# A change to a kernel

A Trainium2 kernel in raw Bass. Each change is traced through the code before it is run; then its result is given, and at the end why.

## The inputs

The reference program's inputs, by name, type and shape:

~~~text
L0_attn_x: float32 [2, 2048, 256]
L0_attn_norm_w: float32 [256]
L0_attn_in_proj_w: float32 [1024, 256]
L0_attn_conv_w: float32 [512, 4]
L0_attn_conv_b: float32 [512]
L0_attn_x_proj_w: float32 [48, 512]
L0_attn_dt_proj_w: float32 [512, 16]
L0_attn_dt_proj_b: float32 [512]
L0_attn_A_log: float32 [512, 16]
L0_attn_D: float32 [512]
L0_attn_out_proj_w: float32 [256, 512]
L0_ffn_w1_w: float32 [1024, 256]
L0_ffn_w1_s: float32 [1024]
L0_ffn_w2_w: float32 [1024, 256]
L0_ffn_w2_s: float32 [1024]
L0_ffn_h1_w: float32 [1024, 1024]
L0_ffn_h1_s: float32 [1024]
L0_ffn_h2_w: float32 [1024, 1024]
L0_ffn_h2_s: float32 [1024]
L0_ffn_w3_w: float32 [256, 1024]
L0_ffn_w3_s: float32 [256]
~~~

## The kernel

This version passes the check below. Parts that the changes do not touch are left out, as marked.

~~~python
from contextlib import ExitStack
import concourse.bass as bass
from concourse import mybir
ALU = mybir.AluOpType
ACT = mybir.ActivationFunctionType
AX = mybir.AxisListType
F32 = mybir.dt.float32
F32R = mybir.dt.float32r
I32 = mybir.dt.int32
P = 128
T = 256
TT = T // P
# ... lines 13 to 15 left out
class Steps:
    def __init__(self, sem, names):
        self.sem, self.names = sem, list(names)
        self.per_chunk = len(self.names)
    def at(self, chunk, name):
        return chunk * self.per_chunk + (2 * self.per_chunk + self.names.index(name) + 1)
    def piece(self, chunk, index):
        return chunk * (16 * self.per_chunk) + index * 16 + (2 * self.per_chunk + 1) * 16
def build(nc, x, in_proj, x_proj, dt_proj, out_proj, w1, w2, h1, h2, w3, cols, w3_s, out):
    B, L, DM = x.shape
    R, DI = dt_proj.shape
    N = (x_proj.shape[1] - R) // 2
    HID = w1.shape[1]
    CONV = 4
    DT, KM, HM = DI // P, DM // P, HID // P
    CHUNKS = B * L // T
    PER_SEQ = L // T
    assert B == 2 and PER_SEQ % 2 == 0 and N % 2 == 0 and (DT, KM, HM, TT) == (4, 2, 8, 2) and DM == T
    at, col_at = 0, {}
# ... lines 35 to 39 left out
    x_in = x.rearrange("b (c t p) d -> (b c) p t d", t=TT, p=P)
    x_out = out.rearrange("b (c t p) d -> (b c) p t d", t=TT, p=P)
    ctx = ExitStack()
    with ctx:
# ... lines 44 to 47 left out
        def sem(name):
            return ctx.enter_context(nc.semaphore(name))
# ... lines 50 to 62 left out
        A = sb("A", [P, DT * N])
        ident = sb("ident", [P, P])
        ones = sb("ones", [P, 1])
        xh = sb("xh", [P, TT, DM])
# ... lines 67 to 74 left out
        hn = e_sp[:, 0:2, :]
        hT = e_sp[:, 2:4, :]
        dtx = xdbl[AT_DT:AT_DT + R, :]
        all_stats = sb("stats", [P, 3, TT, 6])
        hstat, tstat, fstat = (all_stats[:, i, :, :] for i in range(3))
        moments = sb("moments", [P, 3, TT, 2])
        hmv, tmv, fmv = (moments[:, i, :, :] for i in range(3))
        hsm = sb("hsm", [P, 12, TT])
        LOADS, PER_LOAD = 8, N // 8
# ... lines 84 to 88 left out
        CONSTS = (-1.0, -0.5, 1.5, LN_EPS, RMS_EPS)
        consts = sb("consts", [P, len(CONSTS), TT])
        minus_one, minus_half, three_halves, ln_eps, rms_eps = (consts[:, i, :] for i in range(len(CONSTS)))
# ... lines 92 to 99 left out
        xf_hi = sb("xf_hi", [P, KM, T], F32R)
# ... lines 101 to 103 left out
        xf_lo = sb("xf_lo", [P, KM, T], F32R)
        xfT_hi, xfT_lo = xf_hi[:, :, :], xf_lo[:, :, :]
        mr = [sb(f"mr{i}", [P, 2, TT]) for i in range(2)]
# ... lines 107 to 110 left out
        STAGES = [(w, src, k) for w, src, n in ((w_1, w1, KM), (w_2, w2, KM), (w_h1, h1, HM), (w_h2, h2, HM))
# ... lines 112 to 117 left out
        dA = [pb(f"dA{i}", [P, 2, T]) for i in range(2)]
        sT = [pb(f"sT{i}", [P, DI]) for i in range(TT)]
        hP = [pb(f"hP{i}", [P, 2, T]) for i in range(2)]
        fP = [pb(f"fP{i}", [P, 2, T]) for i in range(2)]
# ... lines 122 to 129 stand in the diff
        acc_vec = Steps(sem("acc_vec"), [f"y{t}_{n}" for n in range(N) for t in range(TT)])
        tail_vec = Steps(sem("tail_vec"),
# ... lines 132 to 139 stand in the diff
        tail_act = Steps(sem("tail_act"),
                         ["o_base", "o_norm", "xf", "xf_hi"] + [f"a{m}" for m in range(HM)]
                         + ["silu1", "silu0", "hi0_1", "hi0_0"] + [f"h1_{m}" for m in range(HM - 1)]
                         + ["gelu1_0", f"h1_{HM - 1}", "hi1_0", "gelu1_1", "hi1_1"])
        end_act = Steps(sem("end_act"), [f"h2_{m}" for m in range(HM - 1)]
                        + ["gelu2_0", f"h2_{HM - 1}", "hi2_0", "gelu2_1", "hi2_1", "w3", "norm"])
        head_pe = Steps(sem("head_pe"), ["hT", "z0", "z1", "u0", "u1", "xp", "cT", "d0", "d1"])
        turn_pe = Steps(sem("turn_pe"), [f"t{t}_{n}" for n in range(N) for t in range(TT)])
        tail_pe = Steps(sem("tail_pe"),
                        ["yT0", "yT1", "out", "xfT"] + [f"a{i}" for i in range(HM // 2)] + [f"b{i}" for i in B_ORDER]
                        + [f"h1_{m}" for m in range(HM)])
# ... lines 151 to 157 stand in the diff
        scan_pool = Steps(sem("scan_pool"), [f"{k}{n}" for n in range(N) for k in ("product", "dBu")])
        tail_pool = Steps(sem("tail_pool"), ["x1", "lo0_1", "lo0_0"])
        end_pool = Steps(sem("end_pool"), ["lo1_0", "lo1_1", "lo2_0", "lo2_1", "out", "sum"])
        xh_in = Steps(sem("xh_in"), ["dma"] * 15 + ["landed"])
        xt_in = Steps(sem("xt_in"), ["dma"] * 15 + ["landed"])
        b_stored = Steps(sem("b_stored"), ["dma"] * 15 + ["landed"])
        b_in = [Steps(sem(f"b_in{i}"), range(LOADS // 2)) for i in range(2)]
        out_stored = Steps(sem("out_stored"), ["dma"] * 15 + ["landed"])
        tail_piece_in = Steps(sem("tail_piece_in"), range(TAIL_PIECES))
        tail_piece_used = Steps(sem("tail_piece_used"), range(TAIL_PIECES))
        end_piece_in = Steps(sem("end_piece_in"), range(END_PIECES))
        end_piece_used = Steps(sem("end_piece_used"), range(END_PIECES))
# ... lines 170 to 186 left out
        def start(eng, *steps):
            for s in steps:
                eng.sem_inc(s.sem, 2 * s.per_chunk)
        def iterate(engine, body):
            body(-1, 1, head=True, prepare=True)
            body(0, 0, scan=True, head=True)
            body(1, 1, scan=True, head=True, tail=True)
            with engine.Fori(0, CHUNKS // 2 - 2) as j:
                body(j * 2 + 2, 0, scan=True, head=True, tail=True, end=True,
                     seq_start=(j * 2 == PER_SEQ - 2), j=j)
                body(j * 2 + 3, 1, scan=True, head=True, tail=True, end=True,
                     head_seq_start=(j * 2 == PER_SEQ - 4))
            body(CHUNKS - 2, 0, scan=True, head=True, tail=True, end=True)
            body(CHUNKS - 1, 1, scan=True, tail=True, end=True)
# ... lines 201 to 206 stand in the diff
            return [s for s in range(len(STAGES))
                    if (c, hs) == ((-1, (20, 22, 27, 29)[s]) if s < 4 else (0, 1 + (s - 4) * 8 // 5))]
        def slot(par, n):
            return (n + par) % 3
# ... lines 211 to 221 left out
        def last_reader(c, use, tail=True, end=True):
            def reader(c, name):
                if name[:2] == "yT":
                    return tail_vec, c - 1, f"yz{name[2]}"
                if name == "out":
                    return tail_vec, c - 1, "o_add"
                if name == "xfT":
                    return tail_vec, c - 1, "xf_lo"
# ... lines 230 to 246 left out
        def _(sp):
            start(sp, xh_in, xt_in, out_stored, tail_piece_in, end_piece_in)
            sp.sem_inc(tail_piece_in.sem, 30 * TAIL_PIECES)
            sp.sem_inc(end_piece_in.sem, 30 * END_PIECES)
            sp.dma_start(xh[:, :, :], x_in[0]).then_inc(xh_in.sem, 16)
# ... lines 252 to 261 left out
            def load_stage(s):
                w, src, k = STAGES[s]
                if s >= 3:
                    sp.wait_ge(stage_counted, s - 2)
                rows = src.rearrange("(k p) n -> p k n", p=P)
# ... lines 267 to 272 stand in the diff
            def tiles_of(layer):
                return layer.rearrange("(q k p) (m n) -> m q p k n", k=2, p=P, n=P)
            pairs = HM // 2
# ... lines 276 to 281 stand in the diff
                if end:
                    with sp.If(some_lo[0] != 0):
                        with sp.Fori(0, HM) as m:
                            for q in range(pairs):
                                sp.wait_ge(tail_piece_used.sem, tail_piece_used.at(c - 2, TAIL_PIECES - 1))
                                sp.wait_ge(end_piece_used.sem, end_piece_used.at(c - 2, 0) - 1 + q + m * pairs)
                                sp.dma_start(piece, tiles_of(h2)[m, q]).then_inc(end_piece_in.sem, 16)
# ... lines 289 to 296 left out
                if tail:
                    with sp.If(some_lo[0] != 0):
# ... lines 299 to 302 left out
                        for half in (1, 0):
                            with sp.Fori(0, HM // 2) as m:
                                sp.wait_ge(tail_piece_used.sem,
                                           tail_piece_used.at(c - 1, HM + (1 - half) * HM // 2) - 1 + m)
                                sp.dma_start(piece, tiles_of(w2)[half * HM // 2 + m, 0]).then_inc(tail_piece_in.sem, 16)
# ... lines 308 to 310 left out
                                           tail_piece_used.at(c - 1, 2 * HM) - 1 + q + m * pairs)
                                sp.dma_start(piece, tiles_of(h1)[m, q]).then_inc(tail_piece_in.sem, 16)
                    with sp.Else():
                        sp.nop()
# ... lines 315 to 334 stand in the diff
                pool.memset(consts[:, i, :], v).then_inc(carry_clear, 1)
            pool.wait_ge(carry_clear, 2 + len(CONSTS))
            pool.memset(w_x[:, :, :], 0.0).then_inc(gaps_clear, 1)
# ... lines 338 to 342 left out
            def root(steps, c, names, w, g, s, r):
                w_, h_, g_, s_, sw_, n_, r_ = names
                pool.wait_ge(steps.sem, steps.at(c, w_))
                pool.tensor_tensor(r, w, minus_half, ALU.mult).then_inc(steps.sem, 1)
                pool.tensor_tensor(g, w, minus_half, ALU.pow).then_inc(steps.sem, 1)
                pool.wait_ge(steps.sem, steps.at(c, g_))
                pool.tensor_tensor(s, g, g, ALU.mult).then_inc(steps.sem, 1)
                pool.wait_ge(steps.sem, steps.at(c, s_))
                pool.tensor_tensor(s, s, r, ALU.mult).then_inc(steps.sem, 1)
                pool.wait_ge(steps.sem, steps.at(c, sw_))
                pool.tensor_tensor(s, s, three_halves, ALU.add).then_inc(steps.sem, 1)
                pool.wait_ge(steps.sem, steps.at(c, n_))
                pool.tensor_tensor(r, s, g, ALU.mult).then_inc(steps.sem, 1)
                pool.wait_ge(steps.sem, steps.at(c, r_))
            def normal(steps, c, mark, mv, sm, row):
                w, g, s, m = (sm[:, i, :] for i in range(row + 2, row + 6))
                names = [mark + k for k in ROOT]
                pool.tensor_tensor(m, mv[:, :, 0], minus_one, ALU.mult).then_inc(steps.sem, 1)
                pool.tensor_tensor(w, mv[:, :, 1], ln_eps, ALU.add).then_inc(steps.sem, 1)
                root(steps, c, names[1:8], w, g, s, sm[:, row, :])
                pool.tensor_tensor(sm[:, row + 1, :], m, sm[:, row, :], ALU.mult).then_inc(steps.sem, 1)
            def front(c, par, n):
# ... lines 365 to 374 left out
                pool.tensor_tensor(s[:, :, :], X[par][:, :, :], row[:, None, :].broadcast_to([P, DT, T]),
                                   ALU.mult).then_inc(scan_pool.sem, 1)
                pool.wait_ge(scan_pool.sem, scan_pool.at(c, f"product{n}"))
                pool.tensor_tensor(s[:, :, 0], s[:, :, 0], carried[:, n, :], ALU.add).then_inc(scan_pool.sem, 1)
            def carry_in(c, half, first):
                rows = slice(half * N // 2, (half + 1) * N // 2)
                def clear():
                    pool.wait_ge(head_act.sem, head_act.at(c, "first_decay"))
                    pool.wait_ge(carry_act.sem, carry_act.at(c - 1, f"h{(half + 1) * N // 2 - 1}"))
                    pool.wait_ge(scan_pool.sem, scan_pool.at(c - 1, f"dBu{(half + 1) * N // 2 - 1}"))
                    none = zeros[:, None, :].broadcast_to([P, N // 2, DT])
                    pool.tensor_tensor(carried[:, rows, :], none, none, ALU.add).then_inc(carry_pool.sem, 1)
                def decayed():
                    pool.wait_ge(head_act.sem, head_act.at(c, "first_decay"))
                    pool.wait_ge(carry_act.sem, carry_act.at(c - 1, f"h{(half + 1) * N // 2 - 1}"))
                    pool.wait_ge(scan_pool.sem, scan_pool.at(c - 1, f"dBu{(half + 1) * N // 2 - 1}"))
                    pool.tensor_tensor(carried[:, rows, :], carry[:, rows, :], first_decay[:, rows, :],
                                       ALU.mult).then_inc(carry_pool.sem, 1)
                if isinstance(first, bool):
# ... lines 394 to 397 left out
                else:
                    with pool.If(first):
                        clear()
# ... lines 401 to 426 stand in the diff
                    pool.wait_ge(A_made, 2)
                    pool.tensor_tensor(first_decay[:, :, :], A[:, :].rearrange("p (d n) -> p n d", n=N),
                                       delta[hp][:, None, :, 0].broadcast_to([P, N, DT]),
                                       ALU.mult).then_inc(head_pool.sem, 1)
                    pool.tensor_tensor(X[hp][:, :, :], delta[hp][:, :, :], uc[hp][:, :, :],
                                       ALU.mult).then_inc(head_pool.sem, 1)
# ... lines 433 to 438 left out
            def tail_step(f, fp, hs):
                if hs in (5, 8):
                    s, row = ("o", 0) if hs == 5 else ("x", 6)
                    pool.wait_ge(tail_vec.sem, tail_vec.at(f, f"{s}_aggr"))
                    normal(tail_ln, f, f"{s}_", tmv, tsm, row)
                if hs == 7:
                    pool.wait_ge(tail_act.sem, tail_act.at(f, "o_norm"))
                    pool.wait_ge(out_stored.sem, out_stored.at(f - 2, "landed"))
                    pool.tensor_tensor(x1[fp][:, :, :], xt[:, :, :], o[:, :, :], ALU.add).then_inc(tail_pool.sem, 1)
                if hs == 20:
                    low_part(tail_act, f, "hi0_1", 1).then_inc(tail_pool.sem, 1)
                if hs == 22:
                    low_part(tail_act, f, "hi0_0", 0).then_inc(tail_pool.sem, 1)
            def end_step(g, gp, hs):
                if hs in (0, 1):
                    low_part(tail_act, g, f"hi1_{hs}", hs).then_inc(end_pool.sem, 1)
                if hs in (12, 13):
                    low_part(end_act, g, f"hi2_{hs - 12}", hs - 12).then_inc(end_pool.sem, 1)
                if hs == 16:
                    pool.wait_ge(end_act.sem, end_act.at(g, "w3"))
                    pool.wait_ge(late_in, 16 * LATE)
                    pool.tensor_tensor(o[:, :, :], o[:, :, :], s_3[:, None, :].broadcast_to([P, TT, DM]),
                                       ALU.mult).then_inc(end_pool.sem, 1)
                if hs == 18:
                    pool.wait_ge(end_vec.sem, end_vec.at(g, "aggr"))
                    normal(end_ln, g, "", fmv, fsm, 0)
                if hs == 20:
                    pool.wait_ge(end_act.sem, end_act.at(g, "norm"))
                    pool.tensor_tensor(x1[gp][:, :, :], x1[gp][:, :, :], o[:, :, :], ALU.add).then_inc(end_pool.sem, 1)
            def body(c, par, scan=False, head=False, tail=False, end=False, prepare=False,
                     seq_start=None, head_seq_start=None, j=None):
                for hs in range(HALVES):
# ... lines 471 to 479 left out
                    if end and hs not in (1, 13):
                        end_step(c - 2, par, hs)
                    if tail and hs not in (5, 7):
# ... lines 483 to 490 stand in the diff
            start(pe, head_pe, turn_pe, tail_pe, end_pe, tail_piece_used, end_piece_used)
            pe.wait_ge(ident_made, 3)
            pe.wait_ge(small_in, 16 * SMALL)
# ... lines 494 to 498 left out
            def split_products(dst, w, cols_, hi, lo, ks, used, landed, chunk, piece, second=None):
# ... lines 500 to 502 left out
                for j, i in enumerate(ks if piece is None else range(len(ks))):
# ... lines 504 to 508 left out
                    else:
                        if i % 2 == 0:
                            pe.wait_ge(landed.sem, landed.piece(chunk, piece + i // 2))
# ... lines 512 to 520 left out
            def turn(c, par, n, t):
                if t == 0:
                    pe.wait_ge(scan_vec.sem, scan_vec.at(c, f"d23_{n}"))
                if n > 0:
                    pe.wait_ge(acc_vec.sem, acc_vec.at(c, f"y{t}_{n - 1}"))
                else:
                    pe.wait_ge(acc_vec.sem, acc_vec.at(c - 1, f"y{t}_{N - 1}"))
                for d in range(DT):
                    mm = pe.transpose(sT[t][:, d * P:(d + 1) * P], S[slot(par, n)][:, d, t * P:(t + 1) * P],
# ... lines 530 to 547 stand in the diff
                        m = (2 * q + d + DT) % (2 * DT)
                        mm = products(hP[(q + 1) % 2][:, d, :], lambda k: w_in[:, k, m * P:(m + 1) * P],
                                      lambda k: hT[:, k, :], KM)
                    mm.then_inc(head_pe.sem, 1)
                if hs == 20:
                    pe.wait_ge(head_act.sem, head_act.at(h, "silu1"))
                    products(hP[1][0:XC, 0, :], lambda k: w_x[:, k, :], lambda k: uc[hp][:, k, :],
                             DT).then_inc(head_pe.sem, 1)
                if hs == 22:
                    pe.wait_ge(head_act.sem, head_act.at(h, "dtx"))
                    for t in range(TT):
                        mm = pe.transpose(hP[1][:, 1, t * XC:(t + 1) * XC], xdbl[:, t * P:(t + 1) * P],
                                          ident[0:XC, 0:XC])
                    mm.then_inc(head_pe.sem, 1)
                    for q in range(2):
                        if q == 1:
                            pe.wait_ge(head_act.sem, head_act.at(h, "ct"))
                        for d in range(2):
                            m = 2 * q + d
                            mm = pe.matmul(hP[q][:, d, :], w_dt[:, m * P:(m + 1) * P], dtx, start=True, stop=True)
                        mm.then_inc(head_pe.sem, 1)
            def branch(f, fp, which, i, stream):
                name = f"{'ab'[which]}{i}"
                if name == "a0":
                    pe.wait_ge(tail_vec.sem, tail_vec.at(f, "xf_lo"))
# ... lines 573 to 679 left out
            def body(c, par, scan=False, head=False, tail=False, end=False, prepare=False,
                     seq_start=None, head_seq_start=None, j=None):
                for hs in range(HALVES):
# ... lines 683 to 693 left out
                    if head:
# ... lines 695 to 702 left out
                        mm.then_inc(stage_counted, 1)
                    if isinstance(c, int) and c == 1 and hs == 0:
                        pe.wait_ge(flag_set, 2)
                        some_lo[0] = pe.value_load(some_inexact[0:1, 0:1], min_val=0, max_val=1)
# ... lines 707 to 713 stand in the diff
            act.preload_act_table_set(LN_EXP)
            act.activation(A[:, :], c_("A_log", 0, DT * N), ACT.Exp).then_inc(A_made, 1)
            act.wait_ge(A_made, 1)
            act.mul(A[:, :], A[:, :], -1.0).then_inc(A_made, 1)
            act.wait_ge(A_made, 2)
            def round_stage(s):
# ... lines 720 to 722 left out
                act.copy(w[:, k:k + n, :], staging[s % 3].rearrange("p (k n) -> p k n", k=n)).then_inc(stage_hi, 1)
            def front(c, par, n, half):
# ... lines 725 to 727 left out
                if n >= 1:
                    act.wait_ge(scan_vec.sem, scan_vec.at(c, f"{read}{n - 1}"))
                else:
                    act.wait_ge(scan_vec.sem, scan_vec.at(c - 1, f"{read}{N - 1}"))
                for i in range(2):
                    d = 2 * half + i
                    a = act.activation(dA[half][:, i, 1:], delta[par][:, d, 1:], ACT.Exp,
                                       scale=A[:, d * N + n:d * N + n + 1])
                a.then_inc(decay_act.sem, 1)
            def keep(c, par, n):
                act.wait_ge(scan_vec.sem, scan_vec.at(c, f"d23_{n}"))
                act.copy(carry[:, n, :], S[slot(par, n)][:, :, T - 1]).then_inc(carry_act.sem, 1)
# ... lines 740 to 744 left out
            def load_B(h, hp, q):
                if q == 0:
                    act.wait_ge(b_stored.sem, b_stored.at(h, "landed"))
                last = (q + 1) * PER_LOAD - 1 - 2 * PER_LOAD
                if last >= 0:
                    act.wait_ge(scan_pool.sem, scan_pool.at(h, f"dBu{last}"))
                else:
                    act.wait_ge(scan_pool.sem, scan_pool.at(h - 1, f"dBu{N + last}"))
                row = b_rows[hp, q * PER_LOAD * T:(q + 1) * PER_LOAD * T]
                act.dma_start(Bs[:, q % 2, :, :].rearrange("p n t -> p (n t)"),
                              row.partition_broadcast(P)).then_inc(b_in[q % 2].sem, 16)
            def normed(dst, src, sm, r):
                for t in range(TT):
                    a = act.activation(dst[:, t, :], src[:, t, :], ACT.Identity,
                                       scale=sm[:, r, t:t + 1], bias=sm[:, r + 1, t:t + 1])
                return a
            def halo(h, first):
                ahead, last = u_ext[:, :, 0:CONV - 1], u_ext[:, :, T:T + CONV - 1]
                def clear():
                    act.wait_ge(carry_clear, 2)
                    act.wait_ge(head_vec.sem, head_vec.at(h - 1, "tap2"))
                    act.copy(ahead, zeros[:, :, None].broadcast_to([P, DT, CONV - 1])).then_inc(head_act.sem, 1)
                def shift():
                    act.wait_ge(head_vec.sem, head_vec.at(h - 1, "tap2"))
                    act.copy(ahead, last).then_inc(head_act.sem, 1)
                if isinstance(first, bool):
                    if first:
                        clear()
                    else:
                        shift()
                else:
                    with act.If(first):
# ... lines 777 to 804 stand in the diff
                        a = act.activation(u, u, ACT.Identity,
                                           scale=c_("conv_w", d * CONV + CONV - 1), bias=c_("conv_b", d))
                    a.then_inc(head_act.sem, 1)
                if hs == 21:
                    act.wait_ge(head_pe.sem, head_pe.at(h, "xp"))
                    act.wait_ge(head_pe.sem, head_pe.at(h - 1, "cT"))
                    act.wait_ge(b_stored.sem, b_stored.at(h - 1, "landed"))
                    act.copy(xdbl[:, :], hP[1][0:XC, 0, :]).then_inc(head_act.sem, 1)
                if hs == 22:
                    store_B(h, hp)
                if hs == 22:
                    act.wait_ge(head_pe.sem, head_pe.at(h, "cT"))
                    act.wait_ge(acc_vec.sem, acc_vec.at(h - 2, f"y{TT - 1}_{N - 1}"))
                    act.copy(CT[hp][:, :, :], hP[1][:, 1, 0:TT * XC].rearrange("p (t n) -> p t n", t=TT)[:, :, AT_C:XC])\
                       .then_inc(head_act.sem, 1)
                if hs in (23, 24):
                    q = hs - 23
                    act.wait_ge(head_pe.sem, head_pe.at(h, f"d{q}"))
                    for i in range(2):
                        d = 2 * q + i
                        act.activation(delta[hp][:, d, :], hP[q][:, i, :], ACT.Relu, bias=c_("dt_b", d))
                        a = act.activation(hP[q][:, i, :], hP[q][:, i, :], ACT.Abs, bias=c_("dt_b", d))
                    a.then_inc(head_act.sem, 1)
                if hs == 24:
                    act.wait_ge(head_act.sem, head_act.at(h, "v1"))
                    for q in range(2):
                        a = act.activation(hP[q][:, :, :], hP[q][:, :, :], ACT.Exp, scale=-1.0)
                    a.then_inc(head_act.sem, 1)
                if hs in (24, 28):
                    load_B(h, hp, (hs - 24) // 4)
                if hs == 29:
                    act.wait_ge(head_pool.sem, head_pool.at(h, "first_rate"))
                    act.activation(first_decay[:, :, :], first_decay[:, :, :], ACT.Exp).then_inc(head_act.sem, 1)
                if hs == 26:
                    act.wait_ge(head_vec.sem, head_vec.at(h, "res"))
                    for q in range(2):
                        a = act.activation(hP[q][:, :, :], hP[q][:, :, :], ACT.Ln, bias=1.0)
                    a.then_inc(head_act.sem, 1)
            def silus(h, hp, f, fp, head, tail):
                if tail:
                    act.wait_ge(tail_act.sem, tail_act.at(f, f"a{HM - 1}"))
                    for i in (1, 0):
                        half = slice(i * HM // 2, (i + 1) * HM // 2)
                        act.activation(Rw[:, half, :], Rw[:, half, :], ACT.Silu).then_inc(tail_act.sem, 1)
                if head:
                    act.wait_ge(head_vec.sem, head_vec.at(h, "tap2"))
                    for q in range(2):
                        act.activation(uc[hp][:, 2 * q:2 * q + 2, :], hP[(q + 1) % 2][:, :, :],
                                       ACT.Silu).then_inc(head_act.sem, 1)
                    act.wait_ge(head_act.sem, head_act.at(h, "z1"))
                    act.activation(z[hp][:, :, :], z[hp][:, :, :], ACT.Silu).then_inc(head_act.sem, 1)
                act.preload_act_table_set(LN_EXP)
            def tail_step(f, fp, hs):
# ... lines 858 to 863 stand in the diff
                    normed(o, o, tsm, 0).then_inc(tail_act.sem, 1)
                if hs == 10:
                    act.wait_ge(tail_ln.sem, tail_ln.at(f, "x_nmr"))
                    normed(o, x1[fp], tsm, 6).then_inc(tail_act.sem, 1)
                if hs == 14:
                    act.wait_ge(tail_pe.sem, tail_pe.at(f, "xfT"))
                    act.copy(xfT_hi, ring(1 - fp, "xfT")[:, :, :]).then_inc(tail_act.sem, 1)
                if hs in (16, 17):
                    if hs == 16:
                        act.wait_ge(end_pool.sem, end_pool.at(f - 1, "lo2_1"))
                    for i in (2 * hs - 32, 2 * hs - 31):
                        act.wait_ge(tail_pe.sem, tail_pe.at(f, f"a{i}"))
                        for t in range(2):
                            m = 2 * i + t
                            act.activation(Rw[:, m, :], ring(1 - fp, f"a{i}")[:, t, :], ACT.Copy,
                                           scale=c_("w1_s", m)).then_inc(tail_act.sem, 1)
                if hs in (20, 22):
# ... lines 881 to 884 left out
                    act.wait_ge(tail_vec.sem, tail_vec.at(f, f"b{(half + 1) * HM // 2 - 1}"))
                    act.copy(Ghi[:, rows, :], Rw[:, rows, :]).then_inc(tail_act.sem, 1)
                if 25 <= hs < 32:
                    m = hs - 25
                    if m == 0:
                        act.wait_ge(tail_pool.sem, tail_pool.at(f, "lo0_0"))
# ... lines 891 to 902 left out
            def end_step(g, gp, hs):
# ... lines 904 to 925 left out
                if hs == 15:
                    act.wait_ge(end_pe.sem, end_pe.at(g, "w3"))
                    act.copy(o[:, :, :], ring(gp, "w3")[:, :, :]).then_inc(end_act.sem, 1)
                if hs == 19:
                    act.wait_ge(end_ln.sem, end_ln.at(g, "nmr"))
                    normed(o, o, fsm, 0).then_inc(end_act.sem, 1)
            def body(c, par, scan=False, head=False, tail=False, end=False, prepare=False,
                     seq_start=None, head_seq_start=None, j=None):
                for hs in range(HALVES):
# ... lines 935 to 943 left out
                    if head and hs >= HALVES - 2:
                        front(c + 1, 1 - par, 0, hs % 2)
                    if end:
                        end_step(c - 2, par, hs)
                    if tail:
# ... lines 949 to 962 stand in the diff
            def mark_stage(s):
                w, src, k = STAGES[s]
                n = SC // src.shape[1]
# ... lines 966 to 968 left out
            def stats(steps, c, names, src, stat, mv):
                for t in range(TT):
                    a = dve.bn_stats(stat[:, t, :], src[:, t, :])
                a.then_inc(steps.sem, 1)
                dve.wait_ge(steps.sem, steps.at(c, names[0]))
                dve.memset(gate[:, :], 0.0)
                for t in range(TT):
                    a = dve.bn_aggr(mv[:, t, :], stat[:, t, :])
                a.then_inc(steps.sem, 1)
            def back(c, par, n, half):
                s = S[slot(par, n)]
                if half == 0:
                    dve.wait_ge(scan_pool.sem, scan_pool.at(c, f"dBu{n}"))
                dve.wait_ge(decay_act.sem, decay_act.at(c, f"{('e01_', 'e23_')[half]}{n}"))
                pair = s[:, 2 * half:2 * half + 2, :].rearrange("p d t -> p (d t)")
                a = dve.tensor_tensor_scan(pair, dA[half][:, :, :].rearrange("p d t -> p (d t)"), pair, 0.0,
                                           ALU.mult, ALU.add)
                a.then_inc(scan_vec.sem, 1)
            def gather(c, par, n, t):
                dve.wait_ge(turn_pe.sem, turn_pe.at(c, f"t{t}_{n}"))
                y, w = acc[:, t, :], CT[par][:, t, n:n + 1]
                if n == 0:
                    dve.wait_ge(head_act.sem, head_act.at(c, "ct"))
                    dve.wait_ge(tail_pe.sem, tail_pe.at(c - 1, "yT1"))
                    a = dve.tensor_scalar(y, sT[t][:, :], w, None, ALU.mult)
                else:
# ... lines 995 to 1006 stand in the diff
                        dve.wait_ge(head_vec.sem, head_vec.at(h, f"tap{k - 1}"))
                    for d in range(DT):
                        u = hP[(d // 2 + 1) % 2][:, d % 2, :]
                        a = dve.scalar_tensor_tensor(u, u_ext[:, d, k:k + T], c_("conv_w", d * CONV + k), u,
                                                     ALU.mult, ALU.add)
                    a.then_inc(head_vec.sem, 1)
                if hs == 25:
                    dve.wait_ge(head_act.sem, head_act.at(h, "e"))
                    for q in range(2):
                        a = dve.tensor_scalar(X[hp][:, 2 * q:2 * q + 2, :], hP[q][:, :, :], 1.0, -1.0, ALU.add, ALU.add)
                    a.then_inc(head_vec.sem, 1)
                    dve.wait_ge(head_vec.sem, head_vec.at(h, "t1"))
                    for q in range(2):
                        a = dve.tensor_tensor(X[hp][:, 2 * q:2 * q + 2, :], hP[q][:, :, :],
                                              X[hp][:, 2 * q:2 * q + 2, :], ALU.subtract)
                    a.then_inc(head_vec.sem, 1)
                if hs == 27:
                    dve.wait_ge(head_act.sem, head_act.at(h, "l"))
                    for q in range(2):
                        a = dve.tensor_tensor(hP[q][:, :, :], hP[q][:, :, :], X[hp][:, 2 * q:2 * q + 2, :], ALU.add)
                    a.then_inc(head_vec.sem, 1)
                    dve.wait_ge(head_vec.sem, head_vec.at(h, "log1p"))
# ... lines 1029 to 1031 left out
                    a.then_inc(head_vec.sem, 1)
# ... lines 1033 to 1036 left out
            def tail_step(f, fp, hs, head):
# ... lines 1038 to 1058 left out
                if hs in (19, 21):
                    for i in B_ORDER[hs - 19:hs - 17]:
                        dve.wait_ge(tail_act.sem, tail_act.at(f, f"silu{2 * i // (HM // 2)}"))
                        dve.wait_ge(tail_pe.sem, tail_pe.at(f, f"b{i}"))
                        for t in range(2):
                            m = 2 * i + t
                            dve.scalar_tensor_tensor(Rw[:, m, :], ring(1 - fp, f"b{i}")[:, t, :], c_("w2_s", m),
                                                     Rw[:, m, :], ALU.mult, ALU.mult).then_inc(tail_vec.sem, 1)
            def end_step(g, gp, hs):
                if hs == 17:
                    dve.wait_ge(end_pool.sem, end_pool.at(g, "out"))
                    stats(end_vec, g, ("stats", "aggr"), o, fstat, fmv)
            def body(c, par, scan=False, head=False, tail=False, end=False, prepare=False,
                     seq_start=None, head_seq_start=None, j=None):
                for hs in range(HALVES):
# ... lines 1074 to 1088 left out
                        split_input(c - 1, 1 - par)
                    if end:
                        end_step(c - 2, par, hs)
                    if tail:
# ... lines 1093 to 1098 stand in the diff
                        mark_stage(s)
                    if isinstance(c, int) and c == 0 and hs == HALVES - 1:
                        dve.wait_ge(stage_counted, len(STAGES))
                        dve.tensor_reduce(inexact[:, 0:1], counts, AX.X, ALU.add).then_inc(flag_set, 1)
# ... lines 1103 to 1108 stand in the diff
    import concourse.bacc as _bacc
    from concourse import mybir as _mybir
    from concourse.bass_utils import run_bass_kernel_spmd as _run
    p = 128
    a = {k: _np.asarray(v) for k, v in inputs.items()}
    A, F = "L0_attn_", "L0_ffn_"
    def tiles(v):
        return v.reshape(v.shape[0] // p, p, -1).transpose(1, 0, 2).reshape(p, -1)
    arrays = {
# ... lines 1118 to 1120 left out
        "w1": a[F + "w1_w"].T, "w2": a[F + "w2_w"].T,
        "h1": a[F + "h1_w"].T, "h2": a[F + "h2_w"].T, "w3": a[F + "w3_w"].T,
        "cols": _np.concatenate([tiles(a[k]) for k in (
            A + "conv_w", A + "conv_b", A + "dt_proj_b", A + "D", A + "A_log", A + "norm_w",
# ... lines 1125 to 1135 left out
~~~

## The check

Each version is built for the chip and then run in the instruction-level simulator with its race detector on. The run must end, and the outputs must be finite and agree with the reference within bounds. A version can fail by a data race, a semaphore race, a deadlock, NaN or inf, wrong values, a read of memory that it has not written, or a refusal by the build. The simulator fills memory that was never written with NaN and refuses most reads of bytes that still belong to an earlier tile.

## Change 1, to the kernel above

~~~diff
--- before.py
+++ after.py
@@ -122,8 +122,9 @@
         def c_(name, i, n=1):
             return col[:, col_at[name] + i:col_at[name] + i + n]
         B_ORDER = [(i + HM // 4) % (HM // 2) for i in range(HM // 2)]
+        ahead_vec = Steps(sem("ahead_vec"), ["x_stats", "x_aggr"])
         head_vec = Steps(sem("head_vec"),
-                         ["x_stats", "x_aggr", "tap0", "tap1", "tap2",
+                         ["hT", "tap0", "tap1", "tap2",
                           "t1", "res", "log1p", "delta"])
         scan_vec = Steps(sem("scan_vec"),
                          [f"{k}{n}" for n in range(N) for k in ("d01_", "d23_")])
@@ -132,8 +133,9 @@
                          ["y_d0", "y_d1", "yz0", "yz1", "o_add", "o_stats", "o_aggr", "x_stats", "x_aggr", "xf_lo"] + [f"b{m}" for i in B_ORDER for m in (2 * i, 2 * i + 1)])
         end_vec = Steps(sem("end_vec"),
                         ["stats", "aggr"])
+        ahead_act = Steps(sem("ahead_act"), ["hn"])
         head_act = Steps(sem("head_act"),
-                         ["hn", "hT", "halo", "z0", "z1", "u0", "u1", "cbase", "silu0", "silu1",
+                         ["halo", "z0", "z1", "u0", "u1", "cbase", "silu0", "silu1",
                           "zs", "dtx", "ct", "v0", "v1", "e", "l", "first_decay"])
         decay_act = Steps(sem("decay_act"), [f"{k}{n}" for n in range(N) for k in ("e01_", "e23_")])
         carry_act = Steps(sem("carry_act"), [f"h{n}" for n in range(N)])
@@ -151,7 +153,8 @@
         end_pe = Steps(sem("end_pe"), [f"h2_{m}" for m in range(HM)] + ["w3"])
         head_pool = Steps(sem("head_pool"), ["first_rate", "X"])
         ROOT = ["minus", "w", "h", "g", "s", "sw", "n", "r", "nmr"]
-        head_ln = Steps(sem("head_ln"), ROOT + ["q1", "q2", "w2", "h2", "g2", "s2", "sw2", "n2", "r2", "r12", "nmr12", "mr"])
+        ahead_ln = Steps(sem("ahead_ln"), ROOT + ["q1", "q2", "w2", "h2", "g2", "s2", "sw2", "n2", "r2", "r12", "nmr12"])
+        mr_pool = Steps(sem("mr_pool"), ["mr"])
         tail_ln = Steps(sem("tail_ln"), [f"{s}_{k}" for s in "ox" for k in ROOT])
         end_ln = Steps(sem("end_ln"), ROOT)
         carry_pool = Steps(sem("carry_pool"), ["low", "high"])
@@ -201,6 +204,8 @@
             body(CHUNKS, 0, tail=True, end=True)
             body(CHUNKS + 1, 1, end=True)
         HALVES = 2 * N
+        def another(c):
+            return not (isinstance(c, int) and c + 2 >= CHUNKS)
         def stages_at(c, hs):
             if not isinstance(c, int) or c > 0:
                 return []
@@ -267,6 +272,9 @@
                 n = SC // src.shape[1]
                 sp.dma_start(staging[s % 3].rearrange("p (k n) -> p k n", k=n), rows[:, k:k + n, :])\
                   .then_inc(stage_in[s % 3], 16)
+            def load_row(h):
+                sp.wait_ge(ahead_act.sem, ahead_act.at(h - 1, "hn"))
+                sp.dma_start(xh[:, :, :], x_in[h]).then_inc(xh_in.sem, 16)
             for s in range(3):
                 load_stage(s)
             some_lo = [None]
@@ -276,6 +284,8 @@
             piece = w_piece[:, :].rearrange("p (k n) -> p k n", k=2)
             def body(c, par, scan=False, head=False, tail=False, end=False, prepare=False,
                      seq_start=None, head_seq_start=None, j=None):
+                if head and another(c) and not (isinstance(c, int) and c == 0):
+                    load_row(c + 2)
                 if isinstance(c, int) and c == 1:
                     sp.wait_ge(flag_set, 2)
                     some_lo[0] = sp.value_load(some_inexact[0:1, 0:1], min_val=0, max_val=1)
@@ -315,20 +325,19 @@
                 if end:
                     sp.wait_ge(end_pool.sem, end_pool.at(c - 2, "sum"))
                     sp.dma_start(x_out[c - 2], x1[par][:, :, :]).then_inc(out_stored.sem, 16)
-                if head and not (isinstance(c, int) and c + 2 >= CHUNKS):
-                    sp.wait_ge(head_act.sem, head_act.at(c + 1, "hn"))
-                    sp.dma_start(xh[:, :, :], x_in[c + 2]).then_inc(xh_in.sem, 16)
                 if scan:
                     sp.wait_ge(tail_pool.sem, tail_pool.at(c - 1, "x1"))
                     sp.dma_start(xt[:, :, :], x_in[c]).then_inc(xt_in.sem, 16)
                 if prepare:
                     for s in range(3, len(STAGES)):
+                        if s == 7:
+                            load_row(2)
                         load_stage(s)
             iterate(sp, body)
             sp.wait_ge(out_stored.sem, out_stored.at(CHUNKS - 1, "landed"))
         @block.gpsimd
         def _(pool):
-            start(pool, head_ln, tail_ln, end_ln, head_pool, carry_pool, scan_pool, tail_pool, end_pool)
+            start(pool, ahead_ln, mr_pool, tail_ln, end_ln, head_pool, carry_pool, scan_pool, tail_pool, end_pool)
             pool.memset(carry[:, :, :], 0.0).then_inc(carry_clear, 1)
             pool.memset(zeros[:, :], 0.0).then_inc(carry_clear, 1)
             for i, v in enumerate(CONSTS):
@@ -401,26 +410,26 @@
                     with pool.Else():
                         decayed()
                 pool.wait_ge(carry_pool.sem, carry_pool.at(c, ("low", "high")[half]))
+            def ahead_step(h):
+                pool.wait_ge(ahead_vec.sem, ahead_vec.at(h, "x_aggr"))
+                normal(ahead_ln, h, "", hmv, hsm, 0)
+                r1, m, q, r2 = hsm[:, 0, :], hsm[:, 5, :], hsm[:, 6, :], hsm[:, 9, :]
+                pool.tensor_tensor(q, r1, r1, ALU.mult).then_inc(ahead_ln.sem, 1)
+                pool.wait_ge(ahead_ln.sem, ahead_ln.at(h, "q1"))
+                pool.tensor_tensor(q, q, hmv[:, :, 1], ALU.mult).then_inc(ahead_ln.sem, 1)
+                pool.wait_ge(ahead_ln.sem, ahead_ln.at(h, "q2"))
+                pool.tensor_tensor(q, q, rms_eps, ALU.add).then_inc(ahead_ln.sem, 1)
+                root(ahead_ln, h, ["w2", "h2", "g2", "s2", "sw2", "n2", "r2"], q, hsm[:, 7, :], hsm[:, 8, :], r2)
+                pool.tensor_tensor(hsm[:, 10, :], r1, r2, ALU.mult).then_inc(ahead_ln.sem, 1)
+                pool.wait_ge(ahead_ln.sem, ahead_ln.at(h, "r12"))
+                pool.tensor_tensor(hsm[:, 11, :], m, hsm[:, 10, :], ALU.mult).then_inc(ahead_ln.sem, 1)
             def head_step(h, hp, hs, first):
-                if hs == 3:
-                    pool.wait_ge(head_vec.sem, head_vec.at(h, "x_aggr"))
-                    normal(head_ln, h, "", hmv, hsm, 0)
                 if hs == 4:
-                    r1, m, q, r2 = hsm[:, 0, :], hsm[:, 5, :], hsm[:, 6, :], hsm[:, 9, :]
-                    pool.tensor_tensor(q, r1, r1, ALU.mult).then_inc(head_ln.sem, 1)
-                    pool.wait_ge(head_ln.sem, head_ln.at(h, "q1"))
-                    pool.tensor_tensor(q, q, hmv[:, :, 1], ALU.mult).then_inc(head_ln.sem, 1)
-                    pool.wait_ge(head_ln.sem, head_ln.at(h, "q2"))
-                    pool.tensor_tensor(q, q, rms_eps, ALU.add).then_inc(head_ln.sem, 1)
-                    root(head_ln, h, ["w2", "h2", "g2", "s2", "sw2", "n2", "r2"], q, hsm[:, 7, :], hsm[:, 8, :], r2)
-                    pool.tensor_tensor(hsm[:, 10, :], r1, r2, ALU.mult).then_inc(head_ln.sem, 1)
-                    pool.wait_ge(head_ln.sem, head_ln.at(h, "r12"))
-                    pool.tensor_tensor(hsm[:, 11, :], m, hsm[:, 10, :], ALU.mult).then_inc(head_ln.sem, 1)
-                    pool.wait_ge(head_ln.sem, head_ln.at(h, "nmr"))
+                    pool.wait_ge(ahead_ln.sem, ahead_ln.at(h, "nmr"))
                     pool.wait_ge(tail_act.sem, tail_act.at(h - 2, "o_base"))
                     pool.tensor_tensor(mr[hp][:, :, :], hsm[:, 0:2, :],
                                        zeros[:, 0:2 * TT].rearrange("p (a t) -> p a t", t=TT),
-                                       ALU.add).then_inc(head_ln.sem, 1)
+                                       ALU.add).then_inc(mr_pool.sem, 1)
                 if hs == 28:
                     pool.wait_ge(head_vec.sem, head_vec.at(h, "delta"))
                     pool.wait_ge(carry_pool.sem, carry_pool.at(h - 1, "high"))
@@ -483,8 +492,11 @@
                         tail_step(c - 1, 1 - par, hs)
                     if head:
                         head_step(c + 1, 1 - par, hs, prepare if head_seq_start is None else head_seq_start)
+                    if head and another(c) and hs == 17:
+                        ahead_step(c + 2)
                     if head and hs >= HALVES - 2:
                         front(c + 1, 1 - par, hs - (HALVES - 2))
+            ahead_step(0)
             iterate(pool, body)
         @block.tensor
         def _(pe):
@@ -530,18 +542,17 @@
                                       ident[:, :])
                 mm.then_inc(turn_pe.sem, 1)
             def head_step(h, hp, hs):
-                if hs == 8:
-                    pe.wait_ge(head_act.sem, head_act.at(h, "hn"))
+                if hs == 0:
+                    pe.wait_ge(ahead_act.sem, ahead_act.at(h, "hn"))
                     pe.wait_ge(head_vec.sem, head_vec.at(h - 1, "delta"))
                     for k in range(KM):
                         for t in range(TT):
                             mm = pe.transpose(hP[0][:, k, t * P:(t + 1) * P], hn[:, t, k * P:(k + 1) * P],
                                               ident[:, :])
                     mm.then_inc(head_pe.sem, 1)
-                if 10 <= hs < 14:
-                    q = hs - 10
+                for q in {2: (0, 1), 5: (2,), 6: (3,)}.get(hs, ()):
                     if q == 0:
-                        pe.wait_ge(head_act.sem, head_act.at(h, "hT"))
+                        pe.wait_ge(head_vec.sem, head_vec.at(h, "hT"))
                     elif q >= 2:
                         pe.wait_ge(head_act.sem, head_act.at(h, ("z0", "z1")[q - 2]))
                     for d in range(2):
@@ -707,7 +718,7 @@
             iterate(pe, body)
         @block.scalar
         def _(act):
-            start(act, head_act, decay_act, carry_act, tail_act, end_act, b_stored, b_in[0], b_in[1])
+            start(act, ahead_act, head_act, decay_act, carry_act, tail_act, end_act, b_stored, b_in[0], b_in[1])
             for landed in b_in:
                 act.sem_inc(landed.sem, 30 * (LOADS // 2))
             act.wait_ge(cols_in, 16)
@@ -777,28 +788,22 @@
                         clear()
                     with act.Else():
                         shift()
+            def ahead_step(h):
+                act.wait_ge(ahead_ln.sem, ahead_ln.at(h, "nmr12"))
+                act.wait_ge(head_pe.sem, head_pe.at(h - 1, "hT"))
+                normed(hn, xh, hsm, 10).then_inc(ahead_act.sem, 1)
             def head_step(h, hp, hs, first):
-                if hs == 6:
-                    act.wait_ge(head_ln.sem, head_ln.at(h, "nmr12"))
-                    normed(hn, xh, hsm, 10).then_inc(head_act.sem, 1)
-                if hs == 9:
-                    act.wait_ge(head_pe.sem, head_pe.at(h, "hT"))
-                    for k in range(KM):
-                        a = act.activation(hT[:, k, :], hP[0][:, k, :], ACT.Copy, scale=c_("norm_w", k))
-                    a.then_inc(head_act.sem, 1)
-                if hs == 10:
+                if hs == 4:
                     halo(h, first)
-                if hs in (11, 12):
-                    q = hs - 11
-                    if q == 0:
-                        act.wait_ge(tail_pe.sem, tail_pe.at(h - 2, "out"))
-                    act.wait_ge(head_pe.sem, head_pe.at(h, f"z{q}"))
-                    act.copy(z[hp][:, 2 * q:2 * q + 2, :], hP[(q + 1) % 2][:, :, :]).then_inc(head_act.sem, 1)
-                if hs in (13, 14):
-                    q = hs - 13
+                    act.wait_ge(tail_pe.sem, tail_pe.at(h - 2, "out"))
+                    for q in range(2):
+                        act.wait_ge(head_pe.sem, head_pe.at(h, f"z{q}"))
+                        act.copy(z[hp][:, 2 * q:2 * q + 2, :], hP[(q + 1) % 2][:, :, :]).then_inc(head_act.sem, 1)
+                if hs in (6, 7):
+                    q = hs - 6
                     act.wait_ge(head_pe.sem, head_pe.at(h, f"u{q}"))
                     act.copy(u_ext[:, 2 * q:2 * q + 2, CONV - 1:], hP[(q + 1) % 2][:, :, :]).then_inc(head_act.sem, 1)
-                if hs == 14:
+                if hs == 7:
                     act.wait_ge(head_act.sem, head_act.at(h, "u1"))
                     for d in range(DT):
                         u = hP[(d // 2 + 1) % 2][:, d % 2, :]
@@ -858,6 +863,7 @@
                 if hs == 2:
                     act.wait_ge(xt_in.sem, xt_in.at(f, "landed"))
                     act.wait_ge(end_pool.sem, end_pool.at(f - 2, "sum"))
+                    act.wait_ge(mr_pool.sem, mr_pool.at(f, "mr"))
                     normed(o, xt, mr[fp], 0).then_inc(tail_act.sem, 1)
                 if hs == 6:
                     act.wait_ge(tail_ln.sem, tail_ln.at(f, "o_nmr"))
@@ -949,14 +955,17 @@
                         tail_step(c - 1, 1 - par, hs)
                     if head:
                         head_step(c + 1, 1 - par, hs, prepare if head_seq_start is None else head_seq_start)
+                    if head and another(c) and hs == 28:
+                        ahead_step(c + 2)
                     if hs == 18:
                         silus(c + 1, 1 - par, c - 1, 1 - par, head, tail)
                     for s in stages_at(c, hs):
                         round_stage(s)
+            ahead_step(0)
             iterate(act, body)
         @block.vector
         def _(dve):
-            start(dve, head_vec, scan_vec, acc_vec, tail_vec, end_vec)
+            start(dve, ahead_vec, head_vec, scan_vec, acc_vec, tail_vec, end_vec)
             for half in range(2):
                 dve.memset(dA[half][:, :, :], 0.0).then_inc(gaps_zero, 1)
             dve.wait_ge(cols_in, 16)
@@ -995,12 +1004,17 @@
                     dve.wait_ge(acc_vec.sem, acc_vec.at(c, f"y{t}_{n - 1}"))
                     a = dve.scalar_tensor_tensor(y, sT[t][:, :], w, y, ALU.mult, ALU.add)
                 a.then_inc(acc_vec.sem, 1)
+            def ahead_step(h):
+                dve.wait_ge(xh_in.sem, xh_in.at(h, "landed"))
+                stats(ahead_vec, h, ("x_stats", "x_aggr"), xh, hstat, hmv)
             def head_step(h, hp, hs):
-                if hs == 3:
-                    dve.wait_ge(xh_in.sem, xh_in.at(h, "landed"))
-                    stats(head_vec, h, ("x_stats", "x_aggr"), xh, hstat, hmv)
-                if hs in (15, 16, 17):
-                    k = hs - 15
+                if hs == 1:
+                    dve.wait_ge(head_pe.sem, head_pe.at(h, "hT"))
+                    for k in range(KM):
+                        a = dve.tensor_scalar(hT[:, k, :], hP[0][:, k, :], c_("norm_w", k), None, ALU.mult)
+                    a.then_inc(head_vec.sem, 1)
+                if hs in (11, 12, 13):
+                    k = hs - 11
                     if k == 0:
                         dve.wait_ge(head_act.sem, head_act.at(h, "cbase"))
                     else:
@@ -1093,6 +1107,8 @@
                         tail_step(c - 1, 1 - par, hs, head)
                     if head:
                         head_step(c + 1, 1 - par, hs)
+                    if head and another(c) and hs == 16:
+                        ahead_step(c + 2)
                     if prepare and hs == HALVES - 1:
                         dve.wait_ge(late_in, 16 * LATE)
                     for s in stages_at(c, hs):
@@ -1103,6 +1119,7 @@
                         dve.wait_ge(flag_set, 1)
                         dve.tensor_scalar(some_inexact[:, :], inexact[:, 0:1], 0.0, None,
                                           ALU.is_gt).then_inc(flag_set, 1)
+            ahead_step(0)
             iterate(dve, body)
 def kernel(**inputs):
     import numpy as _np
~~~

### Trace

1. Hunks in order.
- Names: `ahead_vec` (2 steps) takes the head statistics, and `head_vec` gets `hT` in their place. `ahead_act` takes `hn`, and `head_act` drops `hn` and `hT`. `head_ln` becomes `ahead_ln` plus `mr_pool`.
- `another(c)` guards a chunk c+2.
- SP: `load_row` moves to the body's start; row 2 moves into the staging loop; the old load is removed.
- Pool: start list; `ahead_step` at half step 17, for chunk c+2; `mr` stays at 4.
- PE: transposes move from 8 to 0, and products from 10..13 to 2, 2, 5, 6.
- ACT: `hn` moves to half step 28 for c+2; halo and z copies go to 4, u copies to 6 and 7, cbase to 7; `o_base` gains a wait on `mr`.
- DVE: statistics at 16 for c+2, `hT` at 1, taps at 11..13.
- Pool, ACT and DVE each run `ahead_step(0)` before `iterate`.

2. Do the counts match the names?
- `ahead_ln`: `normal` gives minus, w, six from `root`, and nmr, so 9. Then q1, q2, w2, six from `root`, r12 and nmr12 give 11. The list holds 9 + 11 = 20.
- `head_vec`: hT, three taps, t1, res, log1p, delta, so 8 names. The increments at 1, 11..13, 25 and 27 come in that order, the delta increment being the `a.then_inc` after the omitted lines.
- `head_act`: 16 names. `halo` gives one on either branch, then z0, z1 at 4, u0 at 6, u1 and cbase at 7, and the rest unchanged.
- The new semaphores all stand in a `start` list, on the engine that increments them. The values agree.

3. First trip. `xh_in` starts at 32 and the initial DMA brings it to 48; `xh_in.at(0,"landed")` is 32+15+1 = 48. DVE then writes `hmv`. Pool reads it after `ahead_vec.at(0,"x_aggr")` = 4+2 = 6, with the constants cleared by `wait_ge(carry_clear, 2 + len(CONSTS))`. ACT waits for nmr12 and for `head_pe.at(-1,"hT")` = 9+1 = 10, and PE's start already gives 18. `hn(0)` is written before PE's half step 0 of body(-1), which waits for it. That PE step also waits for `head_vec.at(-1,"delta")` = 8+8 = 16, the start value.

4. Are rows loaded once each and in order? Body -1 calls `load_row(1)`, and its `prepare` loop calls `load_row(2)`. Body 0 is excluded, body 1 loads row 3, and a register c loads c+2. The loop's largest c is CHUNKS-3, so the last row is CHUNKS-1. Body CHUNKS-2 is excluded by `another` on all engines. Every row appears once.

5. Does `load_row(2)` before stage 7 block the stages? It waits for `hn(1)`, at ACT's half step 28 of body -1. Stages 0..3 are rounded at 20, 22, 27 and 29 there. Stage 3 is loaded at s=3, before the row, and needs only stage 0 counted. Stage 6's load waits for count 4, which is half step 29 and later than 28 anyway. Stage 7 then waits for stage 4, at body 0 half step 1, already staged. No cycle: `hn(1)` needs row 1, issued at the start of SP's body -1.

6. Middle trip, body c. SP waits at its start for `hn(c+1)`, from ACT half step 28 of body c-1, and issues row c+2. DVE half step 16 waits for it, pool 17 follows, ACT 28 follows. With the residual path taken, the piece loops of SP body c-1 end near half step 31 of that body. The pieces of body c come after the row load, whose wait reaches back only to body c-1. That direction stays backward. Body 1's row load waits for body 0 half step 28, ahead of `flag_set`.

7. Can an early row or statistic overwrite live bytes? Row h waits for `hn(h-1)`. ACT reached that through nmr12, which followed pool's reads of `hmv`, which followed DVE's read of `xh`. Thus `xh`, `hmv`, and `hsm` rows 10 and 11 are free. Rows 0 and 1 of `hsm` are also read by `mr`, at pool half step 4 for chunk c+1; pool rewrites them at 17 for c+2. Before it rewrites row 0, `root` waits at `pool.wait_ge(steps.sem, steps.at(c, w_))` for the increment of a Pool instruction later than the `mr` read, and row 1 is written after that, so this rewrite follows the read.

8. `mr[hp]`: the write for h waits for `o_base(h-2)`, the last reader of that parity. The read for f waits for `mr_pool.at(f,"mr")`, produced in body f-1. The new wait covers the split semaphore.

9. `hn` lives from half step 28 to 0 of the next body. The overwrite waits for `head_pe.at(h-1,"hT")`, so the transposes have read it. `hn` and `hT` are the two halves of `e_sp`, and no printed line uses `e_sp` otherwise; the softplus values sit in `hP` and `X`. The omitted lines cannot be checked for another user.

10. `hT` changes engine. DVE waits for `head_pe` hT(h). That count lies beyond u1(h-1), and matmuls complete in order (the Trainium skill, TensorE page), so the old `hT` has been read. `tensor_scalar` has one PSUM input and a [P,1] SBUF scalar, and writes SBUF: legal, the same form as in `gather`. DVE has waited for `cols_in`.

11. PSUM in `hP`. Transposes write `hP[0]` after delta(h-1), the final reader. Half step 2: q=0 writes `hP[1]` and q=1 writes `hP[0]`, both after DVE's `hT` read finished. q=2 rewrites `hP[1]` after z0, and q=3 rewrites `hP[0]` after z1. The u copies wait for u0 and u1, the cbase for u1, the taps for cbase. No bank has two unordered engines.

12. `u_ext`: halo waits for tap2(h-1). The u0 copy waits for PE's u0, which waited for z0, which counts beyond halo. The shift has read the tail of `u_ext` before it is rewritten.

13. Does ACT half step 4 stall on `tail_pe.at(h-2,"out")`? PE's half step 5 waits for z0, so PE must issue `out` before that. PE's tail placement is omitted. Pool's tail step 5 waits for `o_aggr`, and ACT's step 6 for `o_nmr`, both fed by `out`, so the printed schedule expects it by about 4. `gather` of n=0 also waits for `yT1`, an early step. No printed line shows it later.

14. DVE half step 1 waits on PE half step 0, which waits on items of body c-1. ACT half step 28 waits on pool 17 and PE 0. In the last bodies `hn(CHUNKS-1)` is made in body CHUNKS-3 and used in CHUNKS-2. These cross waits point backwards.

15. Weighing: counts, first values, the row order and the buffer reuses all close. The riskiest new access is the early write of `hn`, closed by `act.wait_ge(head_pe.sem, head_pe.at(h - 1, "hT"))`. The remaining doubts are the unseen PE position of `out` against ACT's wait at 4, and unseen uses of `e_sp`. The forecast is a pass.

Verdict before the run: it passes the check (chance of passing: 80 in 100).

### Result

The version passed the check. It also gave the right result on a Trainium2 chip.

## Why change 1 passed

A near version deadlocked:

~~~text
DeadlockException: Deadlock detected!
simulate(): machine quiescent with 35 timeline(s) still parked — deadlock:
  core 0 I-103: parked on SemWait { wait: SyncWait { sync_type: semaphore, id: 143, ant_name: Some("stage_counted"), wait_mode: sem_ge_imm, wait_value: Some(15), wait_reg: None }, receive_overhead_ns: 0 }
  core 0 I-12234: parked on SemWait { wait: SyncWait { sync_type: semaphore, id: 102, ant_name: Some("scan_vec"), wait_mode: sem_ge_imm, wait_value: Some(82), wait_reg: None }, receive_overhead_ns: 8 }
[cut]
~~~

From that version to this one:

~~~diff
--- before.py
+++ after.py
@@ -273,4 +273,7 @@
                 sp.dma_start(staging[s % 3].rearrange("p (k n) -> p k n", k=n), rows[:, k:k + n, :])\
                   .then_inc(stage_in[s % 3], 16)
+            def load_row(h):
+                sp.wait_ge(ahead_act.sem, ahead_act.at(h - 1, "hn"))
+                sp.dma_start(xh[:, :, :], x_in[h]).then_inc(xh_in.sem, 16)
             for s in range(3):
                 load_stage(s)
@@ -282,7 +285,6 @@
             def body(c, par, scan=False, head=False, tail=False, end=False, prepare=False,
                      seq_start=None, head_seq_start=None, j=None):
-                if head and another(c):
-                    sp.wait_ge(ahead_act.sem, ahead_act.at(c + 1, "hn"))
-                    sp.dma_start(xh[:, :, :], x_in[c + 2]).then_inc(xh_in.sem, 16)
+                if head and another(c) and not (isinstance(c, int) and c == 0):
+                    load_row(c + 2)
                 if isinstance(c, int) and c == 1:
                     sp.wait_ge(flag_set, 2)
@@ -329,4 +331,6 @@
                 if prepare:
                     for s in range(3, len(STAGES)):
+                        if s == 7:
+                            load_row(2)
                         load_stage(s)
             iterate(sp, body)
~~~

The easiest place to break is row 2. DVE's `ahead_step(2)` in body 0, half step 16, waits for `xh_in`, and SP must issue that load while also feeding the weight stages. Here `if s == 7: load_row(2)` puts it ahead of stage 7. `load_stage(6)` waits for count 4 (stage 3, half step 29 of body -1). `hn(1)` comes at half step 28 of that body from row 1, already issued. So row 2 needs nothing from body 0.

The near version issued row 2 at the start of SP's body 0, after every `load_stage`. Its message parks one wait at `stage_counted` 15. That is likely SP in `load_stage(17)`, since the wait is `s - 2`. Count 15 needs stage 14, placed at half step 1 + 10*8//5 = 17 of body 0; stage 13 is at 15. DVE is stuck at 16 for row 2, so the count stays at 14. The parked `scan_vec` 82 agrees: with N = 16 the start is 64, and 64 + 18 is `d23_8`, half step 17.

The deciding rule comes from the code: each engine runs its waits in program order, so a load queued behind a wait must not be needed before that wait can be met. `and not (isinstance(c, int) and c == 0)` keeps row 2 from loading twice.

The trace in hindsight. The forecast was right. Step 5 decided it: it placed row 2 between stages 6 and 7 and found its wait met in body -1. Step 5 did not set row 2's deadline, DVE half step 16 of body 0, beside the stage schedule, which is where the near version hung; step 6 gives that half step only for a middle trip. Step 15 named the `hn` write as riskiest instead. Step 6's "end near half step 31", step 9's other users of `e_sp` and step 13's "expects it by about 4" rested on left-out lines or a guess. The passing run leaves no hang from PE's `out` and no detected conflict over `e_sp` in the tested run.

To carry over. When a consumer moves earlier and its load shares an issuing queue with throttled prologue loads, list the queue's waits ahead of that load and check that each is met before the half step where the consumer's engine blocks. Do this for the first bodies separately, since the steady loop does not show it.
